# A change to a kernel

A Trainium2 kernel in raw Bass. Each change is traced through the code before it is run; then its result is given, and at the end why.

## The inputs

From the reference program:

~~~python
kernel_name = 'mk_vit_tower_d1_tok_img1024_r4_b313bd'
~~~

The reference program's inputs, by name, type and shape:

~~~text
x: float32 [16, 256, 256, 1]
L0_tok_Wa: float32 [1024, 1]
L0_tok_ba: float32 [1]
L0_tok_Wd1: float32 [3072, 3]
L0_tok_bd1: float32 [3]
L0_tok_Wd2: float32 [12288, 3]
L0_tok_bd2: float32 [3]
L0_tok_Wd3: float32 [49152, 3]
L0_tok_bd3: float32 [3]
L0_attn_Wq: float32 [16, 16, 256]
L0_attn_bq: float32 [16, 16]
L0_attn_Wk: float32 [16, 16, 256]
L0_attn_bk: float32 [16, 16]
L0_attn_Wv: float32 [16, 16, 256]
L0_attn_bv: float32 [16, 16]
L0_ffn_router_w1: float32 [256, 128]
L0_ffn_router_w2: float32 [128, 16]
L0_ffn_w1: float32 [16, 256, 512]
L0_ffn_w2: float32 [16, 256, 512]
L0_ffn_w3: float32 [16, 512, 256]
~~~

## The kernel

This version passes the check below. Parts that the changes do not touch are left out, as marked.

~~~python
import math
from contextlib import ExitStack
import concourse.bass as bass
from concourse import mybir
ALU = mybir.AluOpType
ACT = mybir.ActivationFunctionType
AX = mybir.AxisListType
F32 = mybir.dt.float32
F32R = mybir.dt.float32r
F16 = mybir.dt.float16
BF16 = mybir.dt.bfloat16
I32 = mybir.dt.int32
P = 128
BIG = -3.0e38
EPS = 1e-5
class Chain:
    def __init__(self, eng, sem, per, run):
        self.eng, self.sem, self.per, self.base, self.n = eng, sem, per, run * per, 0
    def step(self, ins):
        ins.then_inc(self.sem, 1)
        self.n += 1
    def wait(self):
        self.eng.wait_ge(self.sem, self.base + self.n)
    def end(self):
        assert self.n == self.per, (self.n, self.per)
def build_program(nc, x, Wa, ba, Wd1, bd1, Wd2, bd2, Wd3, bd3, Wq, bq, Wk, bk, Wv, bv, rw1, rw2, w1, w2, w3, out):
    B, S, D, _ = x.shape
    H, HD, _ = Wq.shape
    E, _, F = w1.shape
    RH = rw1.shape[1]
    TT = S // P
    KT = D // P
    NT = B * TT
    J = H // 2
    CAP = -(-512 * 2 // E)
    IT = 4
    G = S // 8
    assert (P, KT, TT, H * HD, RH, IT * G) == (128, 2, 2, D, 128, P)
    h_dram = nc.dram_tensor("h_scratch", [B * S, D], F32, kind="Internal").ap()
    q_dram = nc.dram_tensor("q_scratch", [2, 2, KT * P, S], F32, kind="Internal").ap()
    k_dram = nc.dram_tensor("k_scratch", [2, 2, KT * P, S], F32, kind="Internal").ap()
    rh_dram = nc.dram_tensor("router_scratch", [P, B * S], F32, kind="Internal").ap()
    assert J * 2 * S == B * S
    with ExitStack() as ctx:
        sb = lambda n, s, d=F32: ctx.enter_context(nc.sbuf_tensor(n, s, d))
# ... lines 46 to 55 left out
        with ExitStack() as mid:
            sbm = lambda n, s, d=F32: mid.enter_context(nc.sbuf_tensor(n, s, d))
            WT = {}
# ... lines 59 to 70 left out
def tokenizer(nc, x, Wa, ba, Wd, bd, Wq, Wk, Wv, WT, hacc, h_dram, ident, ident16, identb, maskS, maskT):
    B, S, D, _ = x.shape
    IT, G = 4, S // 8
    NTL = B // IT
    with ExitStack() as ctx:
        sb = lambda n, s, d=F32: ctx.enter_context(nc.sbuf_tensor(n, s, d))
        sem = lambda n: ctx.enter_context(nc.semaphore(n))
        X = [sb(f"x_tile{i}", [P, 8, D]) for i in range(2)]
        Y = [sb(f"rec_tile{i}", [P, 8, D]) for i in range(2)]
# ... lines 80 to 102 left out
        zsum = ctx.enter_context(nc.psum_tensor("zsum", [P, 512], F32))
        wps = [ctx.enter_context(nc.psum_tensor(f"w_ps{i}", [P, 2, D], F32)) for i in range(3)]
# ... lines 105 to 125 left out
        def analysis(c, eng, src, low, band, su, di):
            for l in range(3):
                R, C = 8 >> l, D >> l
# ... lines 129 to 147 left out
        NW = 4 * 4 + 4
# ... lines 149 to 220 left out
        def _(act):
            for i, m in enumerate("qkv"):
                act.wait_ge(wt_ps, i + 1)
                nc.scalar.activation(WT[m][0][:], wps[i][:], ACT.Copy).then_inc(wt_hi, 1)
            for t in range(NTL):
                act.wait_ge(z_ready, t + 1)
                nc.scalar.activation(ez[:], z[:], ACT.Exp).then_inc(exp_ready, 1)
        @block.vector
        def _(v):
# ... lines 230 to 235 left out
            V = nc.vector
            for t in range(NTL):
# ... lines 238 to 289 left out
                for l in (2, 1, 0):
                    R, C = 8 >> (l + 1), D >> (l + 1)
# ... lines 292 to 316 left out
def attention(nc, bq, bk, bv, rw1, WT, hacc, lnA, lnB, QS0, small, rh, q_dram, k_dram, rh_dram, ident, identb,
              h_dram, maskS, maskT, dims):
    B, S, D, H, HD, E = dims
    J = H // 2
    NT = B * S // P
    NB = 12
    with ExitStack() as ctx:
        sb = lambda n, s, d=F32: ctx.enter_context(nc.sbuf_tensor(n, s, d))
        sem = lambda n: ctx.enter_context(nc.semaphore(n))
        ps = lambda n, s, d=F32: ctx.enter_context(nc.psum_tensor(n, s, d))
# ... lines 327 to 331 left out
        QS = [QS0, sb("q_stack1", [P, J, 2, S], F32R)]
        KS = [sb(f"k_stack{i}", [P, J, S], F32R) for i in range(2)]
        VW = 3 * HD + 1
# ... lines 335 to 355 left out
        SR = [ps(f"scores_ps{i}", [P, 512]) for i in range(2)]
        TR = [ps(f"scoresT_ps{i}", [P, 512]) for i in range(2)]
        OP = [ps(f"out_ps{i}", [P, 512]) for i in range(2)]
        M = [ps(f"mix_ps{i}", [P, 2, 256]) for i in range(2)]
# ... lines 360 to 369 left out
        A, V = nc.scalar, nc.vector
        def turns(eng, one):
            for i in range(-3, 2):
                one(i, i % 4)
            with eng.Fori(2, B - 5, 4) as i:
                for y in range(4):
                    one(i + y, (2 + y) % 4)
            for i in range(B - 2, B + 2):
                one(i, i % 4)
        exps_of = [[]] * 2 + [[n, n + 1] for n in range(0, NB, 2)] + [[]] * 4
        scores_of = [[], [0], [1], [2, 3], [4], [5, 6], [7], [8, 9], [10, 11], [], [], []]
        has = lambda i, d: not isinstance(i, int) or 0 <= i + d < B
        tiles = lambda b: slice(2 * b, 2 * b + 2) if isinstance(b, int) else bass.ds(2 * b, 2)
        def v_part(y, x):
            return V1[(y + 2) % 4][:, :, :, x * HD:(x + 1) * HD]
        def probs(p, x, n):
            g, y = n // 3, n % 3
            return PT1[p][x][:, 4 * g:4 * g + 4, :] if y == 2 else PT0[p][x][:, 4 * g + 2 * y:4 * g + 2 * y + 2, :]
# ... lines 388 to 462 left out
        def _(pe):
            pe.wait_ge(router_dma, 16)
            pe.wait_ge(filled, 6)
            def project(m, bank, o, done):
                W = WT[m]
# ... lines 468 to 571 left out
                        if s == 4:
                            project("k", 0, 1, k_ps)
                        if s == 5:
                            pe.wait_ge(q_lo, 2 * (b + 1))
                            project("v", 1, 0, v_ps)
                        if s == 6:
                            project("v", 1, 1, v_ps)
                    if has(i, 1) and s == 9:
                        pe.wait_ge(s_max, NB * (i + 2))
                        if has(i, 2):
                            pe.wait_ge(k_lo, 2 * (i + 3))
                        elif isinstance(i, int) and i > 2:
                            pe.wait_ge(hT_done, i - 2)
                        for tt in range(2):
                            ins = pe.transpose(M[0][0:H, 0, tt * P:(tt + 1) * P], mx[:, tt, :], ident[:])
                        ins.then_inc(m_ps, 1)
                    if has(i, -2) and s == 10:
                        b = i - 2
                        pe.wait_ge(ln2_done, b + 1)
                        if has(i, 1):
                            pe.wait_ge(m_lo, i + 2)
                        elif isinstance(b, int) and b:
                            pe.wait_ge(hT_done, b)
                        for tt in range(2):
                            for kt in range(2):
                                ins = pe.transpose(M[0][:, kt, tt * P:(tt + 1) * P], hn2[:, tt, kt * P:(kt + 1) * P], ident[:])
                        ins.then_inc(hT_ps, 1)
                if has(i, -2):
                    b = i - 2
                    pe.wait_ge(hT_done, b + 1)
                    if has(i, 2):
                        pe.wait_ge(v_sum, i + 3)
                    elif isinstance(b, int) and b:
                        pe.wait_ge(rh_done, b)
                    for kt in range(2):
                        ins = pe.matmul(M[1][:, 0, :], rw1s[:, kt, :], hn2T[:, kt, :], start=(kt == 0), stop=(kt == 1))
                    ins.then_inc(rh_ps, 1)
            turns(pe, one)
        @block.scalar
        def _(act):
            act.wait_ge(c_in, 16 * 3)
            act.wait_ge(filled, 6)
            def exps(b, p, n):
                act.wait_ge(st_ps, NB * b + n + 1)
                if n == 0 and (not isinstance(b, int) or b >= 2):
                    act.wait_ge(o_ps, 4 * (b - 1))
                if n >= 3 or not isinstance(b, int) or b:
                    if n % 3 < 2:
                        act.wait_ge(pb_done, 8 * b + 2 * (n // 3) + n % 3 - 1)
                    else:
                        act.wait_ge(pc_done, 4 * b + n // 3)
                A.activation(pf[n % 3][:], TR[n % 2][:], ACT.Exp, bias=shift[:], scale=float(HD) ** -0.5).then_inc(exp_done, 1)
            def probs_hi(b, p, n):
                act.wait_ge(exp_done, NB * b + n + 1)
                A.activation(probs(p, 0, n), pf[n % 3][:].rearrange("p (a q) -> p a q", a=4 if n % 3 == 2 else 2),
                             ACT.Copy).then_inc(pa_done, 1)
            def parts_hi(b, m, bank, full, dst):
                act.wait_ge(full, b + 1)
                if not isinstance(b, int) or b:
                    act.wait_ge((q_written, k_written)[m], 32 * b)
                for ft in range(2):
                    A.activation(dst[0][:, ft, :], M[bank][:, ft, :], ACT.Identity,
                                 bias=bqk[:, m, ft:ft + 1]).then_inc(qk_hi, 1)
            def one(i, y):
                for s in range(12):
                    if has(i, 2) and s == 0:
                        act.wait_ge(xT_ps, i + 3)
                        A.activation(xT[0][:], M[0][:], ACT.Copy).then_inc(xT_hi, 1)
                    if has(i, 0):
                        for n in exps_of[s]:
                            exps(i, y % 2, n)
                            if n:
                                probs_hi(i, y % 2, n - 1)
                    if has(i, 2) and s == 2:
                        parts_hi(i + 2, 0, 1, q_ps, qf)
                    if has(i, 2) and s == 4:
                        parts_hi(i + 2, 1, 0, k_ps, kf)
                    if has(i, -2):
                        b = i - 2
                        if s == 8:
                            act.wait_ge(ln2_done, b + 1)
                            A.activation(lnA[:, tiles(b), :], hn2[:], ACT.Copy).then_inc(lnA_done, 1)
                        if s == 10:
                            act.wait_ge(hT_ps, b + 1)
                            A.activation(hn2T[:], M[0][:], ACT.Copy).then_inc(hT_done, 1)
                    if has(i, 0) and s == 8:
                        probs_hi(i, y % 2, NB - 1)
                    if has(i, 1) and s == 9:
                        act.wait_ge(m_ps, i + 2)
                        if has(i, 0):
                            act.wait_ge(m_in, 32 * (i + 1))
                        A.activation(mT[0][:], M[0][0:H, 0, :], ACT.Copy, scale=-1.0).then_inc(m_hi, 1)
                    if has(i, 2) and s in (9, 11):
                        act.wait_ge(v_rest if s == 11 else v_sum, i + 3)
                        A.activation(v_part(y, (s - 9) // 2), vf.rearrange("p t (h d) -> p t h d", d=HD),
                                     ACT.Copy).then_inc(v_mid if s == 11 else v_hi, 1)
                if has(i, -2):
                    b = i - 2
                    act.wait_ge(rest_done, b + 1)
                    A.activation(lnB[:, tiles(b), :], hn2[:], ACT.Copy, scale=2048.0).then_inc(lnB_done, 1)
                    act.wait_ge(rh_ps, b + 1)
                    if not isinstance(b, int) or b:
                        act.wait_ge(router_dma, 16 * (b + 2 if isinstance(b, int) and b > B - 3 else b + 1))
                    A.activation(rh_buf, M[1][:, 0, :], ACT.Copy).then_inc(rh_done, 1)
            turns(act, one)
        @block.vector
        def _(v):
            for p in range(4):
                V.memset(V1[p][:, :, :, 3 * HD:VW], 1.0).then_inc(filled, 1)
            V.memset(mv[:], 1.0).then_inc(filled, 1)
            V.memset(shift[:], math.log(2048.0)).then_inc(filled, 1)
            v.wait_ge(c_in, 16 * 3)
            v.wait_ge(filled, 6)
            O = [OP[u][:, 0:8 * VW].rearrange("p (h c) -> p h c", c=VW) for u in range(2)]
            xx, xh, yy, u = rs[:, 0], rs[:, 1], rs[:, 2], rs[:, 3]
            STEPS = 5 + 5 + 13 + 1 + 1
            def max_scores(b, n):
                v.wait_ge(s_ps, NB * b + n + 1)
                if n < 4:
                    V.tensor_reduce(mx[:, 0, 4 * n:4 * n + 4], SR[n % 2][:].rearrange("p (a k) -> p a k", a=4), AX.X,
                                    ALU.max).then_inc(s_max, 1)
                else:
                    j = n - 4
                    V.tensor_reduce(mx[:, 1, 2 * j:2 * j + 2], SR[n % 2][:].rearrange("p (a k) -> p a k", a=2), AX.X,
                                    ALU.max).then_inc(s_max, 1)
            def parts_lo(b, m, bank, src, done):
                v.wait_ge(qk_hi, 4 * b + 2 * m + 2)
                if not isinstance(b, int) or b:
                    v.wait_ge((q_written, k_written)[m], 32 * b)
                for ft in range(2):
                    V.scalar_tensor_tensor(src[1][:, ft, :], M[bank][:, ft, :], bqk[:, m, ft:ft + 1],
                                           src[0][:, ft, :].bitcast(F32), ALU.add, ALU.subtract).then_inc(done, 1)
            def outputs(b, u):
                v.wait_ge(o_ps, 4 * b + u + 1)
                if u or not isinstance(b, int) or b:
                    v.wait_ge(o_done, 4 * b + u)
                V.tensor_reduce(osum, O[u % 2][:, :, 0:3 * HD].rearrange("p h (x d) -> p h d x", d=HD), AX.X,
                                ALU.add).then_inc(o_left, 1)
                V.reciprocal(rden[:], O[u % 2][:, :, 3 * HD]).then_inc(o_left, 1)
                v.wait_ge(o_left, 2 * (4 * b + u + 1))
                V.tensor_tensor(on[:, u // 2, (u % 2) * P:(u % 2 + 1) * P].rearrange("p (h d) -> p h d", d=HD), osum,
                                rden[:].rearrange("p (h o) -> p h o", o=1).broadcast_to([P, H // 2, HD]),
                                ALU.mult).then_inc(o_done, 1)
            def newton(c, k):
                c.wait()
                if k == 0:
                    c.step(V.tensor_scalar(xx, mv[:, :, 1], EPS, None, ALU.add))
                elif k == 1:
                    c.step(V.tensor_scalar(xh, xx, -0.5, None, ALU.mult))
                    c.step(V.tensor_scalar(u.bitcast(I32), xx.bitcast(I32), 1, None, ALU.logical_shift_right))
                elif k == 2:
                    c.step(V.tensor_scalar(yy.bitcast(I32), u.bitcast(I32), -1.0, float(0x5F3759DF), ALU.mult, ALU.add))
                elif k % 3 == 0:
                    c.step(V.tensor_tensor(u, yy, yy, ALU.mult))
                elif k % 3 == 1:
                    c.step(V.tensor_tensor(u, u, xh, ALU.mult))
                else:
                    c.step(V.scalar_tensor_tensor(yy, u, 1.5, yy, ALU.add, ALU.mult))
            def normalise(c, b, k, dst, done):
                for tt in range(2):
                    ins = V.tensor_scalar(dst[:, tt, :], hacc[:, tiles(b), :][:, tt, :], mv[:, k + tt, 0:1], yy[:, k + tt:k + tt + 1],
                                          ALU.subtract, ALU.mult)
                    if tt == 0:
                        c.step(ins)
                    else:
                        ins.then_inc(done, 1)
            def one(i, y):
                c = Chain(v, chain, STEPS, i + 3)
                if isinstance(i, int) and i == 0:
                    v.wait_ge(h_last, 16)
                pad = lambda n: [c.step(V.memset(padding[:, c.n:c.n + 1], 0.0)) for _ in range(n)]
                for s in range(12):
                    if s == 1 and has(i, 2):
                        v.wait_ge(xT_hi, i + 3)
                        V.tensor_tensor(xT[1][:], M[0][:], xT[0][:].bitcast(F32), ALU.subtract).then_inc(xT_lo, 1)
                    if s == 3 and has(i, 2):
                        parts_lo(i + 2, 0, 1, qf, q_lo)
                    if s == 5 and has(i, 2):
                        parts_lo(i + 2, 1, 0, kf, k_lo)
                    if s == 7 and has(i, 2):
                        v.wait_ge(v_ps, i + 3)
                        if has(i, 1):
                            v.wait_ge(v_done, i + 2)
                        V.tensor_tensor(vf, M[1][:], bvb[:].rearrange("p (o n) -> p o n", o=1).broadcast_to([P, 2, D]),
                                        ALU.add).then_inc(v_sum, 1)
                    if has(i, 1):
                        if s == 1 and has(i, 0):
                            v.wait_ge(m_ps, i + 1)
                        for n in scores_of[s]:
                            max_scores(i + 1, n)
                    if s == 0:
                        if has(i, 2):
                            c.wait()
                            if has(i, 1):
                                v.wait_ge(xT_ps, i + 2)
                            normalise(c, i + 2, 2, hn1, ln1_done)
                        else:
                            pad(1)
                    if s == 0 and has(i, -2):
                        outputs(i - 2, 3)
                    if s in (4, 6, 7, 9) and has(i, 0):
                        g = (4, 6, 7, 9).index(s)
                        v.wait_ge(pa_done, NB * i + 3 * g + 3)
                        V.tensor_tensor(probs(y % 2, 1, 3 * g + 2), pf[2][:].rearrange("p (a q) -> p a q", a=4),
                                        probs(y % 2, 0, 3 * g + 2), ALU.subtract).then_inc(pc_done, 1)
                    if s in (2, 4, 8) and has(i, -1):
                        outputs(i - 1, (2, 4, 8).index(s))
                    if s == 1:
                        if has(i, -2):
                            v.wait_ge(o_done, 4 * (i - 1))
                            h_ = hacc[:, tiles(i - 2), :]
                            V.tensor_tensor(h_, h_, on[:], ALU.add).then_inc(h_done, 1)
                            v.wait_ge(h_done, i - 1)
                            c.step(V.memset(tick[:, 0:1], 0.0))
                            for tt in range(2):
                                c.step(V.bn_stats(st[:, tt, :], hacc[:, tiles(i - 2), :][:, tt, :]))
                        else:
                            pad(3)
                        if has(i, 3):
                            for tt in range(2):
                                c.step(V.bn_stats(st[:, 2 + tt, :], hacc[:, tiles(i + 3), :][:, tt, :]))
                        else:
                            pad(2)
                    if s == 2:
                        c.wait()
                        c.step(V.memset(tick[:, 1:2], 0.0))
                        for tt in range(4):
                            if has(i, -2 if tt < 2 else 3):
                                c.step(V.bn_aggr(mv[:, tt, :], st[:, tt, :]))
                            else:
                                pad(1)
                    if s == 3:
                        for k in range(4):
                            newton(c, k)
                    if s == 4:
                        for k in range(4, 6):
                            newton(c, k)
                    if s == 5:
                        for k in range(6, 9):
                            newton(c, k)
                    if s == 6:
                        for k in range(9, 12):
                            newton(c, k)
                    if s == 7:
                        c.wait()
                        if has(i, -2):
                            if not has(i, 2) and isinstance(i, int) and i - 2 > 0:
                                v.wait_ge(lnB_done, i - 2)
                            normalise(c, i - 2, 0, hn2, ln2_done)
                        else:
                            pad(1)
                    if s == 9 and has(i, 1):
                        v.wait_ge(m_hi, i + 2)
                        if has(i, 0):
                            v.wait_ge(m_in, 32 * (i + 1))
                        V.scalar_tensor_tensor(mT[1][:], M[0][0:H, 0, :], -1.0, mT[0][:].bitcast(F32), ALU.mult,
                                               ALU.subtract).then_inc(m_lo, 1)
                c.end()
            turns(v, one)
def top_tokens(nc, rh, rw2, posT, wT, iota, ident, dims):
    B, S, D, E, F, CAP = dims
    R = B * E // P
    IR = B // R
    with ExitStack() as ctx:
        sb = lambda n, s, d=F32: ctx.enter_context(nc.sbuf_tensor(n, s, d))
        sem = lambda n: ctx.enter_context(nc.semaphore(n))
        hid = sb("hid", [P, B * S])
        rw2s = sb("rw2s", [P, E])
        rw2p = sb("rw2_shifted", [P, IR, P])
        L = sb("L", [P, R, S])
        wk = sb("work", [P, R, S])
        top = sb("top8", [P, R, CAP])
        nm = sb("neg_max", [P, R])
        ex = sb("ex", [P, R, S])
        Z = sb("Z", [P, R])
        sel = sb("sel", [P, R, S])
        cum = sb("cum", [P, R, S])
        pos = sb("pos", [P, R, S])
        tot = sb("tot", [P, R])
        ones = sb("ones_row", [P, CAP])
        r1 = sb("w_rest", [P, 2, B * E])
        posP = ctx.enter_context(nc.psum_tensor("pos_ps", [P, 2, B * E], F32))
        wP = ctx.enter_context(nc.psum_tensor("w_ps", [P, 2, B * E], F32))
        LP = [ctx.enter_context(nc.psum_tensor(f"logit_ps{r}", [P, 512], F32)) for r in range(R)]
        rw2_in, rw2_done, silu_done, lg_ps = sem("rw2_in"), sem("rw2_done"), sem("silu_done"), sem("lg_ps")
        nm_done, ex_done, chain, pos_done, w_done, pos_ps, w_ps = (sem(n) for n in (
            "nm_done", "ex_done", "top_chain", "pos_done", "w_done", "pos_psd", "w_psd"))
        block = ctx.enter_context(nc.Block())
        V = nc.vector
        @block.sync
        def _(sp):
            sp.dma_start(rw2s[:], rw2).then_inc(rw2_in, 16)
        @block.scalar
        def _(act):
            for n in range(B // 2):
                nc.scalar.activation(hid[:, 512 * n:512 * (n + 1)], rh[:, 512 * n:512 * (n + 1)], ACT.Silu).then_inc(silu_done, 1)
            for r in range(R):
                act.wait_ge(nm_done, r + 1)
                nc.scalar.activation(ex[:, r], L[:, r], ACT.Exp, bias=nm[:, r:r + 1], accum_out=Z[:, r:r + 1]).then_inc(ex_done, 1)
        @block.tensor
        def _(pe):
            pe.wait_ge(rw2_done, 1 + IR)
            for b in range(B):
                pe.wait_ge(silu_done, b // 2 + 1)
                ins = pe.matmul(LP[b // IR][:, 0:S], rw2p[:, b % IR, :], hid[:, b * S:(b + 1) * S], start=(b % IR == 0),
                                stop=(b % IR == IR - 1))
                if b % IR == IR - 1:
                    ins.then_inc(lg_ps, 1)
            for done, src, dst, full in ((pos_done, pos, posP, pos_ps), (w_done, ex, wP, w_ps)):
                pe.wait_ge(done, R)
                for r in range(R):
                    for tt in range(2):
                        ins = pe.transpose(dst[:, tt, r * P:(r + 1) * P], src[:, r, tt * P:(tt + 1) * P], ident[:])
                ins.then_inc(full, 1)
        @block.vector
        def _(v):
            c = Chain(v, chain, 0, 0)
            c.step(V.memset(ones[:], 1.0))
            c.wait()
            c.step(V.tensor_tensor_scan(iota[:], ones[:], ones[:], 0.0, ALU.add, ALU.bypass))
            V.memset(rw2p[:], 0.0).then_inc(rw2_done, 1)
            v.wait_ge(rw2_in, 16)
            v.wait_ge(rw2_done, 1)
            for i in range(IR):
                V.tensor_copy(rw2p[:, i, i * E:(i + 1) * E], rw2s[:]).then_inc(rw2_done, 1)
            for r in range(R):
                v.wait_ge(lg_ps, r + 1)
                c.step(V.tensor_copy(L[:, r], LP[r][:, 0:S]))
            c.wait()
            for k in range(CAP // 8):
                for r in range(R):
                    src = (L if k == 0 else wk)[:, r]
                    if k:
                        c.wait()
                    c.step(V.max(top[:, r, 8 * k:8 * k + 8], src))
                    if k == 0:
                        c.wait()
                        V.tensor_scalar(nm[:, r:r + 1], top[:, r, 0:1], -1.0, None, ALU.mult).then_inc(nm_done, 1)
                for r in range(R):
                    src = (L if k == 0 else wk)[:, r]
                    c.wait()
                    c.step(V.match_replace(wk[:, r], top[:, r, 8 * k:8 * k + 8], src, BIG))
            c.wait()
            c.step(V.tensor_scalar(sel[:], wk[:], BIG, None, ALU.is_le))
            c.wait()
            for r in range(R):
                c.step(V.tensor_tensor_scan(cum[:, r], sel[:, r], sel[:, r], 0.0, ALU.add, ALU.bypass))
            c.wait()
            V.tensor_tensor(pos[:], cum[:], sel[:], ALU.mult).then_inc(pos_done, R)
            v.wait_ge(ex_done, R)
            c.step(V.reciprocal(Z[:], Z[:]))
            c.wait()
            for r in range(R):
                c.step(V.scalar_tensor_tensor(wk[:, r], ex[:, r], Z[:, r:r + 1], sel[:, r], ALU.mult, ALU.mult))
            c.wait()
            c.step(V.tensor_reduce(tot[:], wk[:], AX.X, ALU.add))
            c.wait()
            c.step(V.tensor_scalar(tot[:], tot[:], 1e-9, None, ALU.add))
            c.wait()
            c.step(V.reciprocal(tot[:], tot[:]))
            c.wait()
            for r in range(R):
                V.tensor_scalar(ex[:, r], wk[:, r], tot[:, r:r + 1], None, ALU.mult).then_inc(w_done, 1)
            v.wait_ge(pos_ps, 1)
            c.step(V.tensor_copy(posT[:], posP[:]))
            v.wait_ge(w_ps, 1)
            c.step(V.tensor_copy(wT[:, :, :, 0], wP[:]))
            c.wait()
            c.step(V.tensor_tensor(r1[:], wP[:], wT[:, :, :, 0], ALU.subtract))
            c.wait()
            c.step(V.tensor_copy(wT[:, :, :, 1], r1[:]))
            c.wait()
            c.step(V.tensor_tensor(r1[:], r1[:], wT[:, :, :, 1], ALU.subtract))
            c.wait()
            c.step(V.tensor_copy(wT[:, :, :, 2], r1[:]))
            c.wait()
def ffn(nc, ctx, w1, w2, w3, hacc, lnA, lnB, posT, wT, iota, ident16, out, dims):
    B, S, D, E, F, CAP = dims
    PR = E // 2
    FT = F // P
    HB = B // 2
    N = HB * CAP
    ST = N // P
    assert (FT, HB, N, CAP) == (4, 8, 512, 64)
    sb = lambda n, s, d=F32: ctx.enter_context(nc.sbuf_tensor(n, s, d))
    sem = lambda n: ctx.enter_context(nc.semaphore(n))
    ps = lambda n, s, d=F32: ctx.enter_context(nc.psum_tensor(n, s, d))
    raw = [sb(f"w_raw{i}", [P, 1024]) for i in range(2)]
    Wx = [[[sb(f"w{m + 1}_{x}{i}", [P, 1024], F32R) for x in ("hi", "lo")] for m in range(3)] for i in range(2)]
    OH = [sb(f"onehot{i}", [P, 2, B, 2, CAP], F16) for i in range(2)]
    ohT = [sb(f"onehotT{i}", [P, 2, S], F32R) for i in range(2)]
    xg = [[sb(f"xg_{x}{i}", [P, 2, N], F32R) for x in ("hi", "lo")] for i in range(2)]
    sg = [sb(f"silu_g{i}", [P, N]) for i in range(2)]
    hf = [sb(f"hidden{i}", [P, N]) for i in range(2)]
    hp = [sb(f"hidden_{x}", [P, FT, N], F32R) for x in ("hi", "lo")]
    Y = [sb(f"y_{x}", [P, B, D], F32R) for x in ("hi", "lo")]
    wpair = [sb(f"pair_weight{i}", [P, 2, B, 6], BF16) for i in range(2)]
    ws = [sb(f"slot_weight{i}", [P, 2, HB]) for i in range(2)]
    GP = [ps(f"gate_ps{i}", [P, N]) for i in range(2)]
    VP = [ps(f"value_ps{i}", [P, N]) for i in range(2)]
    YP = [ps(f"y_ps{i}", [P, 2, D]) for i in range(2)]
    XP = ps("gather_ps", [P, N])
    TP = ps("turn_ps", [P, 512])
    TP16 = TP[:, 0:256].bitcast(F16)
    zero = sb("zero_col", [P, 1])
    zeroed = sem("zeroed")
    raw_in = [sem(f"raw_in{i}") for i in range(2)]
    (wsplit, oh_done, ws_ps, ws_done, g_ps, v_ps, silu_done, hf_done, hh_done, hl_done, gath_ps, xh_done, xl_done,
     y_ps, y_hi, y_lo, comb_ps, comb_add, oht_ps, oht_done, out_done) = (sem(n) for n in (
         "wsplit", "oh_done", "slotw_ps", "slotw_done", "s_g_ps", "s_v_ps", "silu_g_done", "hf_done", "hh_done",
         "hl_done", "s_gath_ps", "xh_done", "xl_done", "s_y_ps", "y_hi_done", "y_lo_done", "comb_ps", "comb_add",
         "oht_ps", "oht_done", "out_done"))
    block = ctx.enter_context(nc.Block())
    T, A, V = nc.tensor, nc.scalar, nc.vector
    PASSES = ((0, 0), (0, 1), (1, 0))
    def pairs(eng, one):
        one(0, 0, True, False)
        with eng.Fori(1, PR - 2, 2) as pr:
            one(pr, 1, False, False)
            one(pr + 1, 0, False, False)
        one(PR - 1, 1, False, True)
    later = lambda n: not isinstance(n, int) or n > 0
    @block.sync
    def _(sp):
        def one(pr, par, first, last):
            for e2 in range(2):
                for m, w in enumerate((w1, w2, w3)):
                    n = 3 * e2 + m
                    e = 2 * pr + e2 if isinstance(pr, int) else sp.snap(2 * pr + e2)
                    src = w[e] if isinstance(pr, int) else w[bass.ds(e, 1)].rearrange("o a b -> (o a) b")
                    if not first or n >= 2:
                        sp.wait_ge(wsplit, 12 * pr + 2 * (n - 1))
                    sp.dma_start(raw[n % 2][:].rearrange("p (t c) -> p t c", c=src.shape[1]),
                                 src.rearrange("(t p) c -> p t c", p=P)).then_inc(raw_in[n % 2], 16)
        pairs(sp, one)
        for s in range(B // 2):
            sp.wait_ge(comb_add, 2 * HB * (PR - 1) + 2 * s + 2)
            sp.dma_start(out.rearrange("b (t p) d -> p (b t) d", p=P)[:, 4 * s:4 * s + 4, :],
                         hacc[:, 4 * s:4 * s + 4, :]).then_inc(out_done, 16)
        sp.wait_ge(out_done, 16 * (B // 2))
    @block.gpsimd
    def _(g):
        nc.gpsimd.memset(zero[:], 0.0).then_inc(zeroed, 1)
        g.wait_ge(zeroed, 1)
        def one(pr, par, first, last):
            for e2 in range(2):
                if not first:
                    g.wait_ge(y_ps, 2 * (4 * (pr - 1) + 2 * e2 + 2))
                for m in range(3):
                    n = 3 * e2 + m
                    g.wait_ge(raw_in[n % 2], 16 * (3 * pr + n // 2 + 1))
                    hi, lo = Wx[e2][m]
                    nc.gpsimd.tensor_tensor(hi[:], raw[n % 2][:], zero[:].broadcast_to([P, 1024]), ALU.add).then_inc(wsplit, 1)
                    g.wait_ge(wsplit, 12 * pr + 2 * n + 1)
                    nc.gpsimd.tensor_tensor(lo[:], raw[n % 2][:], hi[:].bitcast(F32), ALU.subtract).then_inc(wsplit, 1)
        pairs(g, one)
    @block.tensor
    def _(pe):
        def gather(Tn, par, e2, c, n):
            m, part = n // 2, n % 2
            if n:
                pe.wait_ge((xl_done, xh_done)[part], 2 * Tn + (n + 1) // 2)
            elif later(Tn):
                pe.wait_ge(xl_done, 2 * Tn)
            src = (lnA, lnB)[part]
            for b in range(HB):
                for tt in range(2):
                    ins = pe.matmul(XP[:, b * CAP:(b + 1) * CAP], src[:, 2 * (HB * c + b) + tt, m * P:(m + 1) * P],
                                    OH[par][:, tt, HB * c + b, e2, :], start=(tt == 0), stop=(tt == 1))
            ins.then_inc(gath_ps, 1)
        def slot_weights(pr, par):
            if later(pr - 1):
                pe.wait_ge(oht_done, 8 * (pr - 1))
            for b in range(B):
                for tt in range(2):
                    ins = pe.matmul(TP[:, 256 + 6 * b:256 + 6 * b + 6], OH[par][:, tt, b].rearrange("p e s -> p (e s)"),
                                    wpair[par][:, tt, b, :], start=(tt == 0), stop=(tt == 1))
            ins.then_inc(ws_ps, 1)
        def turn_onehot(pp, par, s):
            if s or later(pp):
                pe.wait_ge(oht_done, 8 * pp + s)
            if s == 0:
                pe.wait_ge(ws_done, 4 * PR if isinstance(pp, int) and pp == PR - 1 else 4 * (pp + 2))
            for x in range(2):
                for tt in range(2):
                    ins = pe.transpose(TP16[:, x * S + tt * P:x * S + (tt + 1) * P],
                                       OH[par][:, tt, 2 * s + x].rearrange("p e s -> p (e s)"), ident16[:])
            ins.then_inc(oht_ps, 1)
        def combine(pp, s):
            pe.wait_ge(oht_done, 8 * pp + s + 1)
            for x in range(2):
                if s % 4:
                    pe.wait_ge(comb_add, 2 * HB * pp + 2 * s - 1 + x)
                for tt in range(2):
                    for y in range(2):
                        ins = pe.matmul(YP[x][:, tt, :], ohT[s % 2][:, x, tt * P:(tt + 1) * P], Y[y][:, 2 * s + x, :],
                                        start=(y == 0), stop=(y == 1))
                ins.then_inc(comb_ps, 1)
        def combine_two(pr, par, e2, c, ft, U, first):
            if e2 or first:
                return
            s = 4 * c + ft
            if ft == 0:
                pe.wait_ge(y_lo, 8 * U)
            combine(pr - 1, s)
            if s + 1 < 8:
                turn_onehot(pr - 1, 1 - par, s + 1)
        def unit(pr, par, e2, c, first, last):
            U = 4 * pr + 2 * e2 + c
# ... lines 1081 to 1124 left out
        def one(pr, par, first, last):
            if first:
                pe.wait_ge(oh_done, 3)
                for n in range(4):
                    gather(0, 0, 0, 0, n)
                slot_weights(0, 0)
            for e2 in range(2):
                for c in range(2):
                    unit(pr, par, e2, c, first, last)
            turn_onehot(pr, par, 0)
# ... lines 1135 to 1144 left out
    def _(act):
        def x_hi(Tn, c, m):
            act.wait_ge(gath_ps, 4 * Tn + 2 * m + 1)
            A.activation(xg[c][0][:, m, :], XP[:], ACT.Copy).then_inc(xh_done, 1)
        def turned(pp, s):
            act.wait_ge(oht_ps, 8 * pp + s + 1)
            A.activation(ohT[s % 2][:], TP16.rearrange("p (x t) -> p x t", x=2), ACT.Copy).then_inc(oht_done, 1)
        def hidden_hi(U, ft):
            act.wait_ge(hf_done, 4 * U + ft + 1)
            A.activation(hp[0][:, ft, :], hf[ft % 2][:], ACT.Copy).then_inc(hh_done, 1)
        def unit(pr, par, e2, c, first, last):
            U = 4 * pr + 2 * e2 + c
# ... lines 1157 to 1177 left out
        def one(pr, par, first, last):
            if first:
                for m in range(2):
                    x_hi(0, 0, m)
            for e2 in range(2):
                for c in range(2):
                    unit(pr, par, e2, c, first, last)
            turned(pr, 0)
# ... lines 1186 to 1189 left out
    def _(v):
        def onehot(pr, par):
            w_ = wT[:].rearrange("p t (b e) x -> p t b (e x)", e=E)
            w_ = w_[:, :, :, 6 * pr:6 * pr + 6] if isinstance(pr, int) else w_[:, :, :, bass.ds(6 * pr, 6)]
            V.tensor_copy(wpair[par][:], w_).then_inc(oh_done, 1)
            for tt in range(2):
                p_ = posT[:, tt, :].rearrange("p (b e o) -> p b e o", e=E, o=1)
                p_ = p_[:, :, 2 * pr:2 * pr + 2] if isinstance(pr, int) else p_[:, :, bass.ds(2 * pr, 2)]
                V.tensor_tensor(OH[par][:, tt], iota[:].rearrange("p (b e s) -> p b e s", b=1, e=1).broadcast_to([P, B, 2, CAP]),
                                p_.broadcast_to([P, B, 2, CAP]), ALU.is_equal).then_inc(oh_done, 1)
        def slot_weights(pr, par):
            v.wait_ge(ws_ps, pr + 1)
            if later(pr - 1):
                v.wait_ge(y_hi, 32 * (pr - 1))
                v.wait_ge(y_lo, 32 * (pr - 1))
            for e2 in range(2):
                src = TP[64 * e2:64 * e2 + 64, 256:256 + 6 * B].rearrange("p (b two e x) -> p two e b x", two=2, e=2, x=3)
                for b2 in range(2):
                    V.tensor_reduce(ws[par][64 * b2:64 * b2 + 64, e2, :], src[:, b2, e2], AX.X, ALU.add).then_inc(ws_done, 1)
        def x_lo(Tn, c, m):
            v.wait_ge(gath_ps, 4 * Tn + 2 * m + 2)
            V.tensor_scalar(xg[c][1][:, m, :], XP[:], 1.0 / 2048, None, ALU.mult).then_inc(xl_done, 1)
        def hidden_lo(U, ft):
            v.wait_ge(hh_done, 4 * U + ft + 1)
            V.tensor_tensor(hp[1][:, ft, :], hf[ft % 2][:], hp[0][:, ft, :].bitcast(F32), ALU.subtract).then_inc(hl_done, 1)
        def add(pp, s):
            for x in range(2):
                b = 2 * s + x
                v.wait_ge(comb_ps, 2 * HB * pp + b + 1)
                V.tensor_tensor(hacc[:, 2 * b:2 * b + 2, :], YP[x][:], hacc[:, 2 * b:2 * b + 2, :], ALU.add).then_inc(comb_add, 1)
        def unit(pr, par, e2, c, first, last):
            U = 4 * pr + 2 * e2 + c
# ... lines 1222 to 1251 left out
        def one(pr, par, first, last):
            if first:
                onehot(0, 0)
                for m in range(2):
                    x_lo(0, 0, m)
                slot_weights(0, 0)
            for e2 in range(2):
                for c in range(2):
                    unit(pr, par, e2, c, first, last)
# ... lines 1261 to 1263 left out
_INS = ["x", "L0_tok_Wa", "L0_tok_ba", "L0_tok_Wd1", "L0_tok_bd1", "L0_tok_Wd2", "L0_tok_bd2", "L0_tok_Wd3", "L0_tok_bd3",
        "L0_attn_Wq", "L0_attn_bq", "L0_attn_Wk", "L0_attn_bk", "L0_attn_Wv", "L0_attn_bv", "L0_ffn_router_w1",
        "L0_ffn_router_w2", "L0_ffn_w1", "L0_ffn_w2", "L0_ffn_w3"]
def kernel(**inputs):
# ... lines 1268 to 1272 left out
    for name in _INS:
        a = _np.ascontiguousarray(inputs[name])
        arrays[f"in_{name}"] = a
        args.append(nc.dram_tensor(f"in_{name}", a.shape, mybir.dt.from_np(a.dtype), kind="ExternalInput").ap())
    shape = inputs["x"].shape[:3]
    args.append(nc.dram_tensor("out_0", shape, F32, kind="ExternalOutput").ap())
# ... lines 1279 to 1282 left out
~~~

## The check

Each version is built for the chip and then run in the instruction-level simulator with its race detector on. The run must end, and the outputs must be finite and agree with the reference within bounds. A version can fail by a data race, a semaphore race, a deadlock, NaN or inf, wrong values, a read of memory that it has not written, or a refusal by the build. The simulator fills memory that was never written with NaN and refuses most reads of bytes that still belong to an earlier tile.

## Change 1, to the kernel above

~~~diff
--- before.py
+++ after.py
@@ -769,8 +769,8 @@
                             pad(1)
                     if s == 0 and has(i, -2):
                         outputs(i - 2, 3)
-                    if s in (4, 6, 7, 9) and has(i, 0):
-                        g = (4, 6, 7, 9).index(s)
+                    if s in (5, 6, 8, 9) and has(i, 0):
+                        g = (5, 6, 8, 9).index(s)
                         v.wait_ge(pa_done, NB * i + 3 * g + 3)
                         V.tensor_tensor(probs(y % 2, 1, 3 * g + 2), pf[2][:].rearrange("p (a q) -> p a q", a=4),
                                         probs(y % 2, 0, 3 * g + 2), ALU.subtract).then_inc(pc_done, 1)
~~~

### Trace

1. Single hunk, in `one` on the vector queue of `attention`: the low-part subtraction for groups g=0..3 moves from s = 4, 6, 7, 9 to s = 5, 6, 8, 9. Thus g=0 moves from 4 to 5 and g=2 from 7 to 8; g=1 and g=3 stay. Touched: `pf[2]`, `probs(y % 2, 0/1, 3 * g + 2)`, a wait on `pa_done`, an increment of `pc_done`. Operands, shapes and increment counts are the same.

2. Who waits on `pc_done`? Among the printed lines, scalar `exps`, with n % 3 == 2: `act.wait_ge(pc_done, 4 * b + n // 3)`, guarded by n >= 3 or a nonzero b. For b=0: n=2 has no wait, n=5 needs 1, n=8 needs 2, n=11 needs 3. The printed increment is one per group on the vector queue, four per batch, which matches the 4b term. The wait protects `pf[2]` from being rewritten before the subtraction has read it.

3. Scalar order within a turn. `exps_of` gives s=2: 0,1; s=3: 2,3; s=4: 4,5; s=5: 6,7; s=6: 8,9; s=7: 10,11. So at s=4 the queue holds exps(4), probs_hi(3), exps(5), probs_hi(4), and after that loop `if has(i, 2) and s == 4: parts_hi(i + 2, 1, 0, k_ps, kf)`. exps(5) thus stands ahead of the key parts on an in-order queue.

4. Vector order at s=5, top to bottom: `parts_lo(i + 2, 1, 0, kf, k_lo)`, then `max_scores` for 5 and 6, then the moved subtraction for g=0, then Newton steps. At s=4 only `max_scores(i + 1, 4)`, `outputs(i - 1, 1)` and Newton steps remain, so no `pc_done` increment comes before `parts_lo` in this turn.

5. Does `parts_lo` at s=5 depend on scalar work behind exps(5)? It begins with `v.wait_ge(qk_hi, 4 * b + 2 * m + 2)`. Take i=0, so b=2, m=1: the threshold is 12. `parts_hi` increments `qk_hi` twice per call. Turns i=-2 and i=-1 give batches 0 and 1, totalling 8; turn 0 adds 2 at s=2 (10) and 2 at s=4 (12). The wait therefore needs the key call at scalar s=4, the one behind exps(5).

6. exps(5) at i=0 has b=0, n=5: `pc_done` >= 1. Turns below 0 fail `has(i, 0)`, so the semaphore is 0 until the vector queue reaches g=0 of turn 0. That instruction now stands behind the wait for `qk_hi` >= 12. The cycle is: scalar exps(5) waits for vector g=0; vector g=0 stands behind `parts_lo`; `parts_lo` waits for scalar `parts_hi(2, 1, ...)`; that stands behind exps(5).

7. Could the condition be absent in turn 0? The ffn assertion HB == 8 with HB = B // 2 gives B=16, so `has(0, 2)` and `has(0, 0)` are both true. Before the edit, g=0 at vector s=4 waited only for `pa_done` >= 3, met by probs_hi(2) at scalar s=3, so it preceded the `parts_lo` wait and the cycle did not exist.

8. Could omitted lines release it? The left-out part between 388 and 462 holds other queues of this block. A `pc_done` increment there would break the count of four per batch used by thresholds 4b+1 through 4b+3, and an extra `qk_hi` increment would break 4b + 2m + 2. Those counts are filled exactly by the printed increments.

9. Group g=2 at s=8: exps(11) at scalar s=7 needs `pc_done` >= 4b+3. Between vector s=7 and the new place stand `v_ps`, `max_scores` 8 to 11 and `ln1`/`ln2` work. Score production is left out, so this place is not decided here; it would be reached only after turn 0 s=5, which does not happen.

10. Does a race come before the stop? Until then, the subtraction is merely later, and the `pf[2]` rewrite by exps(5) is held by its wait. The `PT1` low part has not been written and its readers wait on completion counts. Nothing printed loses an ordering.

11. Weighing: the circular wait of step 6 holds on every schedule, in turn 0, before any output. The forecast is a deadlock between the scalar and vector queues, exps(5) against `parts_lo` of batch 2.

Verdict before the run: it deadlocks (chance of passing: 2 in 100).

### Result

The version deadlocked.

~~~text
DeadlockException: Deadlock detected!
simulate(): machine quiescent with 54 timeline(s) still parked — deadlock:
  core 0 I-1042: parked on SemWait { wait: SyncWait { sync_type: semaphore, id: 138, ant_name: Some("a_k_lo"), wait_mode: sem_ge_imm, wait_value: Some(6), wait_reg: None }, receive_overhead_ns: 0 }
  core 0 I-1510: parked on SemWait { wait: SyncWait { sync_type: semaphore, id: 150, ant_name: Some("a_exp_done"), wait_mode: sem_ge_imm, wait_value: Some(6), wait_reg: None }, receive_overhead_ns: 29 }
~~~

## Trying a fix

Step 6 found the cycle. The parked `a_exp_done` wait for 6 lacks exps(5) of batch 0; the parked `a_k_lo` wait for 6 lacks `parts_lo` of batch 2. The g=0 subtraction must precede that `parts_lo` within s == 5.

~~~diff
--- before.py
+++ after.py
@@ -747,4 +747,9 @@
                     if s == 3 and has(i, 2):
                         parts_lo(i + 2, 0, 1, qf, q_lo)
+                    if s in (5, 6, 8, 9) and has(i, 0):
+                        g = (5, 6, 8, 9).index(s)
+                        v.wait_ge(pa_done, NB * i + 3 * g + 3)
+                        V.tensor_tensor(probs(y % 2, 1, 3 * g + 2), pf[2][:].rearrange("p (a q) -> p a q", a=4),
+                                        probs(y % 2, 0, 3 * g + 2), ALU.subtract).then_inc(pc_done, 1)
                     if s == 5 and has(i, 2):
                         parts_lo(i + 2, 1, 0, kf, k_lo)
@@ -770,9 +775,4 @@
                     if s == 0 and has(i, -2):
                         outputs(i - 2, 3)
-                    if s in (5, 6, 8, 9) and has(i, 0):
-                        g = (5, 6, 8, 9).index(s)
-                        v.wait_ge(pa_done, NB * i + 3 * g + 3)
-                        V.tensor_tensor(probs(y % 2, 1, 3 * g + 2), pf[2][:].rearrange("p (a q) -> p a q", a=4),
-                                        probs(y % 2, 0, 3 * g + 2), ALU.subtract).then_inc(pc_done, 1)
                     if s in (2, 4, 8) and has(i, -1):
                         outputs(i - 1, (2, 4, 8).index(s))
~~~

At s == 5 the subtraction waits only for `pa_done` from probs_hi(2), issued at scalar s=3, so exps(5) and then `parts_hi` are released. Counts stay at four per batch. Groups 1 and 2 now also precede the `max_scores` of their steps, which should be harmless. The main risk is `outputs(i - 1, 1)`, now ahead of g=0: its left-out matmul likely does not stand behind exps(5). Chance of passing: 82 in 100.

The patched version passed the check.

The run bears out the cause, and the patch cures the fault. "within s == 5" is too narrow: at s == 4, as before the change, the block also comes ahead of `parts_lo`. The forecast's doubt about `outputs(i - 1, 1)` was a guess at left-out lines. All groups keep the steps of change 1, but g=1 and g=2 also move ahead of `max_scores`, which no run tested alone. The patched version was not run on a chip.

## Why change 1 failed

An in-order queue must not put the increment that frees a second queue behind a wait which that second queue can satisfy only after it has been freed. This follows from the code's waits; before the change, the subtraction at s=4 stood ahead of the `parts_lo` wait. The Trainium skill's page "TensorE: Matmul & The Clock Gate" calls the ScalarE and VectorE queues strict FIFO, so a chip would hang too (not run).

The trace in hindsight. The trace's forecast of a deadlock was right, and steps 5 and 6 decided it. Step 9 is false in "`ln1`/`ln2` work": the `ln1_done` normalisation stands at s=0, and only the `ln2_done` one is at s=7. Of the rest of its list, `v_ps` and `max_scores` 8 and 9 already stood ahead of the old place of g=2 at s=7; only `max_scores` 10 and 11 are new ahead of it. Step 8 infers from counts what the left-out lines hold, and step 10's "its readers wait on completion counts" rests on left-out lines. The first result settles step 8's doubt about a hidden release, since the run parked. The patched version passes with g=2 at s=8, but ahead of `max_scores` 10 and 11; the place behind them, which step 9 left open, stays undecided.

To carry over. When an instruction that releases another engine is moved later in an in-order queue, list each wait it now stands behind and check whether that wait's producer is queued behind the wait being released.
